# Transformer stack with adapter, ALiBi and paged attention and quantised feed-forward layer

A Trainium2 kernel in raw Bass, and a series of changes to it. Each change is traced through the code, then its result is given.

The kernel runs a stack of layers over 8 batch items of 128 tokens: an attention layer with per-item adapter weights, a routed low-rank feed-forward layer, two grouped attention layers (the second reading a paged key and value cache) and a quantised feed-forward layer. Each engine has its own instruction stream per layer, mostly a loop over items or over 64 (head, item) pairs, with two-slot buffers chosen by parity. SP and Pool load weights, inputs and cache rows. PE writes products and transposes into eight PSUM banks that ACT and DVE drain, mostly into one SBUF arena reused from layer to layer. Ordering between engines is by counted semaphores, and `Chain` adds a wait between dependent instructions of one engine.

## The inputs

The reference program's inputs, by name, type and shape:

~~~text
x: float32 [8, 128, 512]
itok_B_1_14: int32 [8]
itok_B_3_7: int32 [8]
itok_B_9_3973: int32 [8]
itok_Bx16_0_63: int32 [8, 16]
itok_B_207_1644: int32 [8]
L0_cond_weight: float32 [16, 512, 512]
L0_attn_Wq: float32 [512, 512]
L0_attn_Wk: float32 [512, 512]
L0_attn_Wv: float32 [512, 512]
L0_attn_Wo: float32 [512, 512]
L0_cond2_A: float32 [8, 512, 16]
L0_cond2_B: float32 [8, 16, 512]
L0_ffn_A_w: float32 [512, 512]
L0_ffn_B_w: float32 [512, 512]
L0_ffn_Wq_w: float32 [16, 512]
L0_ffn_keys: float32 [64, 16]
L1_cond_conv_w: float32 [1, 1, 5]
L1_attn_w_qkv: float32 [512, 6144]
L1_attn_w_o: float32 [4096, 512]
L1_cond2_Wq: float32 [4096, 512]
L1_cond2_Wk: float32 [1024, 512]
L1_cond2_Wv: float32 [1024, 512]
L1_cond2_Wo: float32 [512, 4096]
L1_cond2_q_norm_w: float32 [128]
L1_cond2_k_norm_w: float32 [128]
L1_cond2_k_cache: float32 [64, 32, 8, 128]
L1_cond2_v_cache: float32 [64, 32, 8, 128]
L1_ffn_gamma: float32 [512]
L1_ffn_beta: float32 [512]
L1_ffn_w1: float32 [512, 512]
L1_ffn_b1: float32 [512]
L1_ffn_w3: float32 [512, 512]
L1_ffn_b3: float32 [512]
~~~

## The kernel

This version passes the check below. Parts that the changes do not touch are left out, as marked.

~~~python
from contextlib import ExitStack
import numpy as np
import concourse.bass as bass
from concourse import mybir
ALU = mybir.AluOpType
ACT = mybir.ActivationFunctionType
AX = mybir.AxisListType.X
F32 = mybir.dt.float32
BF16 = mybir.dt.bfloat16
I32 = mybir.dt.int32
P = 128
B = 8
D = 512
KT = D // P
H0, HD0 = 32, 16
QUADS = H0 // 4
R0 = 16
NAD = 8
NEXP, ERANK = 64, 8
RDIM = 16
G, GH, HD = 8, 4, 128
ITEMS = G * B
QKV = (GH + 2) * HD
PAGE, SLOTS = 32, 16
CACHED = PAGE * SLOTS
NKEY = CACHED + P
HALF = NKEY // 2
CHUNKS = CACHED // P
TAPS = 5
NEG = -1e30
BIG = 3e38
MAGIC = 12582912.0
TWO_PI_HI, TWO_PI_MID, TWO_PI_LO = 6.28125, 0.0019354820251464844, -1.7484556025237907e-07
EPS_RMS, EPS_LN = 1e-6, 1e-5
CONST_COLS = {}
_at = 0
for _name, _n in (("ident", P), ("cos0", D), ("sin0", D), ("causal", P), ("hmask", 8), ("adapter", 1),
                  ("shift", TAPS * P), ("iota", D), ("invfreq", HD // 2), ("token", 1), ("inpage", 1),
                  ("kvhead", G * CHUNKS)):
    CONST_COLS[_name] = (_at, _at + _n)
    _at += _n
NCONST = _at
def shape_constants():
    p = np.arange(P)
    c = np.zeros((P, NCONST), np.float32)
    def put(name, v):
        a, b = CONST_COLS[name]
        c[:, a:b] = np.asarray(v, np.float32).reshape(P, b - a) if np.size(v) == P * (b - a) else v
# ... lines 49 to 51 left out
    put("cos0", np.tile(np.concatenate([np.cos(ang), np.cos(ang)], 1), (1, H0)))
    put("sin0", np.tile(np.concatenate([-np.sin(ang), np.sin(ang)], 1), (1, H0)))
# ... lines 54 to 57 left out
    put("iota", np.tile(np.arange(D), (P, 1)))
    put("invfreq", np.tile((1.0 / 10000.0 ** (np.arange(0, HD, 2, dtype=np.float32) / HD)).astype(np.float32), (P, 1)))
    put("token", p)
    put("inpage", (p % PAGE) * G)
    put("kvhead", np.tile(np.repeat(np.arange(G), CHUNKS), (P, 1)))
# ... lines 63 to 69 left out
class Chain:
    def __init__(self, eng, sem):
        self.eng, self.sem, self.n = eng, sem, 0
    def at(self, n):
        self.n = n
    def mark(self, ins):
        ins.then_inc(self.sem, 1)
        self.n = self.n + 1
        return self.n
    def link(self, ins, after=None):
        n = self.mark(ins)
        self.eng.wait_ge(self.sem, n)
        if after:
            after(self.eng)
def pick(ap, i, n=1):
    return ap[:, bass.ds(i, n), :].rearrange("p a b -> p (a b)")
def heads(ap, n):
    return ap.rearrange("p (h d) -> p h d", h=n)
def build(nc, T, phases=99):
    ctx = ExitStack()
    with ctx:
        def sb(name, shape, dt=F32):
            return ctx.enter_context(nc.sbuf_tensor(name, shape, dt))
        def sem(name):
            return ctx.enter_context(nc.semaphore(name))
        PS = ctx.enter_context(nc.psum_tensor("PS", [P, 8, 512], F32))
        def bank(k, n=512, a=0):
            return PS[:, k, a:a + n]
# ... lines 98 to 107 left out
        onehot = sb("onehot", [P, B])
        arena = sb("arena", [P, 27136])
        def area(a, n):
            return arena[:, a:a + n]
        s_const = sem("const_loaded")
        s_store = sem("output_stored")
        s_passed = sem("wait_passed")
        def apart(eng):
            eng.sem_inc(s_passed, 1)
        w0 = area(0, 4 * KT * D).rearrange("p (w t n) -> p w t n", w=4, t=KT)
        wc = area(8192, 2 * KT * D).rearrange("p (s t n) -> p s t n", s=2, t=KT)
        xs = area(12288, 2 * D).rearrange("p (s t n) -> p s t n", s=2, t=KT)
        yT = area(13312, D).rearrange("p (t n) -> p t n", t=KT)
        qrot = area(13824, 2 * D).rearrange("p (w n) -> p w n", w=2)
        rtmp = area(14848, D)
# ... lines 123 to 144 left out
        def sp_layer0(sp):
            sp.dma_start(consts[:], T["consts"]).then_inc(s_const, 16)
            sp.dma_start(ids[:], T["ids1"].unsqueeze(0)).then_inc(s_const, 16)
            for w, name in enumerate(("wq0", "wk0", "wv0", "wo0")):
                sp.dma_start(w0[:, w, :, :], T[name].rearrange("(t p) n -> p t n", p=P)).then_inc(s_const, 16)
            sp.dma_start(x_res[:], T["x"].rearrange("b s d -> s b d")).then_inc(s_const, 16)
            sp.wait_ge(s_const, 16 * NLOAD0)
            with sp.Fori(0, B // 2) as pair:
                for par in range(2):
                    b = 2 * pair + par
                    which = sp.value_load(ids[0:1, bass.ds(b, 1)], min_val=0, max_val=15)
                    sp.wait_ge(s_ymm, b)
                    sp.dma_start(wc[:, par, :, :].unsqueeze(1),
                                 T["wcT"][bass.ds(which, 1), :, :].rearrange("a (t p) n -> p a t n", p=P)
                                 ).then_inc(s_wc[par], 16)
                    sp.dma_start(xs[:, par, :, :].unsqueeze(1),
                                 T["xT"][bass.ds(b, 1), :, :].rearrange("a (t p) n -> p a t n", p=P)
                                 ).then_inc(s_wc[par], 16)
        def pe_layer0(pe):
            def y_product(b, par):
                pe.wait_ge(s_wc[par], 16 * (b - par) + 32)
                for t in range(KT):
                    for k in range(KT):
                        mm = pe.matmul(bank(7, P, t * P), wc[:, par, k, t * P:(t + 1) * P], xs[:, par, k, :],
                                       start=(k == 0), stop=(k == KT - 1))
                mm.then_inc(s_ymm, 1)
            def qkv(b):
                pe.wait_ge(s_y, b + 1)
# ... lines 173 to 176 left out
            def qk_transposes(b):
                for w in range(2):
                    pe.wait_ge(s_rot, 2 * b + w + 1)
                    for t in range(KT):
                        mm = pe.transpose(bank(5 + w, P, t * P), qrot[:, w, t * P:(t + 1) * P], ident)
                    mm.then_inc(s_qkT, 1)
            def scores(b, j, first=False):
                n = QUADS * b + j
                if not (first and j < 2):
                    pe.wait_ge(s_pr, n - 1)
                mmout = bank(j % 2)
                pe.matmul(mmout, qT0[:, j // 2, :],
                          kbd[:, j // 2, 4 * (j % 2):4 * (j % 2) + 4, :].rearrange("p h n -> p (h n)"),
                          start=True, stop=False)
                pe.matmul(mmout, identb[:], causalb[:], start=False, stop=True).then_inc(s_sc, 1)
# ... lines 192 to 206 left out
            def pe_v(b):
                return v0[:, vslot[0], :]
# ... lines 209 to 217 left out
            def step(b, par, first=False, last=False):
                vslot[0] = par
                pe.wait_ge(s_qT, b + 1)
                pe.wait_ge(s_kbd, b + 1)
                if not last:
                    if not first:
                        pe.wait_ge(s_oTc, b)
                    pe.wait_ge(s_v, b + 1)
                    y_product(b + 1, 1 - par)
                for j in range(QUADS):
                    scores(b, j, first)
                    if j == 2:
                        pe.wait_ge(s_v, b + 1)
                        if not first:
                            pe.wait_ge(s_x1, b)
                    if j >= 2:
                        weighted(b, j - 2, first)
                    if j == 3 and not last:
                        qkv(b + 1)
                weighted(b, QUADS - 2)
                weighted(b, QUADS - 1)
                if not last:
                    qk_transposes(b + 1)
                    pe.wait_ge(s_v, b + 2)
                out_product(b)
# ... lines 243 to 254 left out
        def dve_layer0(dve):
            ch = Chain(dve, s_dve0)
            def y_copy(b):
                dve.wait_ge(s_ymm, b + 1)
                dve.tensor_copy(yT.rearrange("p t n -> p (t n)"), bank(7)).then_inc(s_y, 1)
# ... lines 260 to 269 left out
            ROT = 3
# ... lines 271 to 294 left out
            PER_STEP = 2 * ROT + QUADS + 1
            def step(b, last=False):
                ch.at(2 * ROT + b * PER_STEP)
                if not last:
                    y_copy(b + 1)
                for j in range(QUADS):
                    row_max(b, j)
                    if j >= 2:
                        probT_copy(b, j - 2)
                    if j == 5 and not last:
                        rotate(b + 1, 0)
                    if j == 7 and not last:
                        rotate(b + 1, 1)
                probT_copy(b, QUADS - 2)
                probT_copy(b, QUADS - 1)
                o_scale(b)
                if not last:
                    k_masked(b + 1)
                add_out(b)
# ... lines 314 to 330 left out
            def exps(b, j, first=False):
                n = QUADS * b + j
                act.wait_ge(s_max, n + 1)
                if not (first and j < 2):
                    act.wait_ge(s_pT, n - 1)
                for h in range(4):
                    op = act.activation(prob[:, j % 2, h * P:(h + 1) * P], bank(j % 2, P, h * P), ACT.Exp,
                                        bias=nmax[:, j % 2, h:h + 1], scale=float(HD0) ** -0.5,
                                        accum_out=rsum[:, 4 * j + h:4 * j + h + 1])
                op.then_inc(s_pr, 1)
            def step(b, par, first=False, last=False):
                for j in range(QUADS):
                    exps(b, j, first)
                    if j == 5 and not last:
                        v_copy(b + 1, 1 - par)
                if not last:
                    qT_copy(b + 1)
                act.wait_ge(s_oT, b + 1)
                act.activation(oT.rearrange("p t n -> p (t n)"), bank(7), ACT.Copy).then_inc(s_oTc, 1)
# ... lines 350 to 391 left out
        NLOADF = 9
# ... lines 393 to 400 left out
        def pe_ffn(pe):
            def x_transposes(b):
                pe.wait_ge(s_xc, b + 1)
                for t in range(KT):
                    mm = pe.transpose(bank(0, P, t * P), xc[:, t * P:(t + 1) * P], ident)
                mm.then_inc(s_xcT, 1)
            def adapter_down(b):
                pe.wait_ge(s_xcTc, b + 1)
                for k in range(KT):
                    mm = pe.matmul(bank(1, P), loraB[:, k, :], xcT[:, k, :], start=(k == 0), stop=(k == KT - 1))
                mm.then_inc(s_dn, 1)
            def z_scores(b):
                pe.wait_ge(s_dnc, b + 1)
                pe.matmul(bank(3, NEXP), down, route, start=True, stop=True)
                pe.matmul(bank(2), down, up, start=True, stop=True).then_inc(s_zs, 1)
            def zg_transposes(b):
                pe.wait_ge(s_zg, b + 1)
                for t in range(KT):
                    mm = pe.transpose(bank(4, P, t * P), zg[:, t * P:(t + 1) * P], ident)
                mm.then_inc(s_zgT, 1)
            def ffn_out(b):
                pe.wait_ge(s_zgTc, b + 1)
                for k in range(KT):
                    mm = pe.matmul(bank(5), zgT[:, k, :], ffnB[:, k, :], start=(k == 0), stop=(k == KT - 1))
                mm.then_inc(s_fo, 1)
# ... lines 426 to 434 left out
                mm = pe.matmul(bank(2, NEXP), loraA[:, k, :], route_o[:, k, :], start=(k == 0), stop=(k == KT - 1))
            mm.then_inc(s_pre, 1)
            x_transposes(0)
            adapter_down(0)
            pe.wait_ge(s_prec, 3)
            z_scores(0)
            with pe.Fori(0, B - 1) as b:
                x_transposes(b + 1)
                zg_transposes(b)
                adapter_down(b + 1)
                pe.wait_ge(s_x2, b)
                ffn_out(b)
                z_scores(b + 1)
            zg_transposes(B - 1)
            pe.wait_ge(s_x2, B - 1)
            ffn_out(B - 1)
            pe.wait_ge(s_ym, 1)
            pe.wait_ge(s_conv, 1)
            pe.matmul(bank(6, B), convm[:], ymean, start=True, stop=True).then_inc(s_yc, 1)
        def dve_ffn(dve):
            ch = Chain(dve, s_dvef)
            def masked_down(b):
                dve.wait_ge(s_dn, b + 1)
                dve.tensor_scalar(down, bank(1, P), onehot[:, bass.ds(b, 1)], None, ALU.mult).then_inc(s_dnc, 1)
            def gates(b):
                dve.wait_ge(s_zs, b + 1)
                ch.link(dve.tensor_copy(sc0, bank(3, NEXP)), apart)
                ch.link(dve.max(top1, sc0), apart)
                dve.tensor_scalar(fsm[:, 0:1], top1[:, 0:1], -1.0, None, ALU.mult).then_inc(s_tm, 1)
                ch.link(dve.match_replace(sc1, top1, sc0, -BIG), apart)
                ch.link(dve.max(top2, sc1), apart)
                ch.link(dve.match_replace(sc2, top2, sc1, -BIG))
                ch.link(dve.tensor_tensor(esel, sc0, sc2, ALU.not_equal))
                dve.wait_ge(s_ex, b + 1)
                ch.link(dve.tensor_tensor_reduce(sc1, ex, esel, 1.0, 0.0, ALU.mult, ALU.add, fsm[:, 1:2]))
                ch.link(dve.reciprocal(fsm[:, 2:3], fsm[:, 1:2]))
                ch.link(dve.tensor_scalar(sc2, sc1, fsm[:, 2:3], 2.0, ALU.mult, ALU.mult))
            GATES = 9
            def z_gated(b):
                dve.tensor_tensor(heads(zg, NEXP), heads(bank(2), NEXP),
                                  sc2.unsqueeze(2).broadcast_to([P, NEXP, ERANK]), ALU.mult).then_inc(s_zg, 1)
            def add_ffn(b):
                dve.wait_ge(s_fo, b + 1)
                dve.tensor_tensor(pick(x_res, b), bank(5), pick(x_res, b), ALU.add).then_inc(s_x2, 1)
                dve.wait_ge(s_x2, b + 1)
                ch.link(dve.scalar_tensor_tensor(out=rtmp, in0=cst["iota"], scalar=small_f[:, bass.ds(B + b, 1)],
                                                 in1=pick(x_res, b), op0=ALU.is_lt, op1=ALU.mult,
# ... lines 482 to 495 left out
            dve.tensor_copy(up, bank(0)).then_inc(s_prec, 1)
            dve.tensor_copy(route_o.rearrange("p t n -> p (t n)"), bank(1, KT * NEXP)).then_inc(s_prec, 1)
            dve.wait_ge(s_pre, 2)
            dve.tensor_copy(route, bank(2, NEXP)).then_inc(s_prec, 1)
            masked_down(0)
            gates(0)
# ... lines 502 to 519 left out
        def act_ffn(act):
            def x_fixed(b):
                act.activation(xc, pick(x_res, b), ACT.Copy).then_inc(s_xc, 1)
            def xT_copy(b):
                act.wait_ge(s_xcT, b + 1)
                act.activation(xcT.rearrange("p t n -> p (t n)"), bank(0), ACT.Copy).then_inc(s_xcTc, 1)
            def router_exp(b):
                act.wait_ge(s_tm, b + 1)
                act.activation(ex, sc0, ACT.Exp, bias=fsm[:, 0:1]).then_inc(s_ex, 1)
            act.wait_ge(s_x1, B)
            x_fixed(0)
# ... lines 531 to 534 left out
            def items(b, last=False):
                xT_copy(b + 1)
                act.wait_ge(s_zgT, b + 1)
                act.activation(zgT.rearrange("p t n -> p (t n)"), bank(4), ACT.Copy).then_inc(s_zgTc, 1)
                if not last:
                    x_fixed(b + 2)
# ... lines 541 to 544 left out
            act.wait_ge(s_zgT, B)
            act.activation(zgT.rearrange("p t n -> p (t n)"), bank(4), ACT.Copy).then_inc(s_zgTc, 1)
            act.wait_ge(s_ym, 2)
            act.activation(egate, egate, ACT.Exp).then_inc(s_eg, 1)
        hb = ftmp[:, 0:2 * D].rearrange("p (s n) -> p s n", s=2)
        class Turn:
            def __init__(self, name, gate, ready, count):
                self.gate, self.ready, self.count = gate, ready, count
                self.s_h, self.s_T, self.s_c = sem(f"{name}_fixed"), sem(f"{name}_transposed"), sem(f"{name}T_copied")
            def act(self, act):
                act.wait_ge(self.ready, self.count)
                with act.Fori(0, B // 2) as pair:
                    for par in range(2):
                        b = 2 * pair + par
                        act.wait_ge(self.s_T, 2 * pair)
                        if self.gate is None:
                            op = act.activation(hb[:, par, :], pick(x_res, b), ACT.Copy)
                        else:
                            op = act.activation(hb[:, par, :], pick(x_res, b), ACT.Copy,
                                                scale=self.gate[:, bass.ds(b, 1)])
                        op.then_inc(self.s_h, 1)
            def pe(self, pe):
                with pe.Fori(0, B // 2) as pair:
                    for par in range(2):
                        b = 2 * pair + par
                        pe.wait_ge(self.s_h, b + 1)
                        pe.wait_ge(self.s_c, 2 * pair)
                        for t in range(KT):
                            mm = pe.transpose(bank(par, P, t * P), hb[:, par, t * P:(t + 1) * P], ident)
                        mm.then_inc(self.s_T, 1)
            def dve(self, dve):
                with dve.Fori(0, B // 2) as pair:
                    for par in range(2):
                        b = 2 * pair + par
                        dve.wait_ge(self.s_T, b + 1)
                        dve.tensor_copy(pick(xT_all, b), bank(par)).then_inc(self.s_c, 1)
        turn1 = Turn("h1", gate8, s_g8, 1)
        w_qkv = area(0, 2 * KT * QKV).rearrange("p (s t n) -> p s t n", s=2, t=KT)
# ... lines 583 to 610 left out
        PSF = PS[:].rearrange("p k n -> p (k n)")
        QB = 4 * 512
# ... lines 613 to 617 left out
        s_seed, s_root, s_chp = sem("norm_guesses"), sem("norm_factors"), sem("pool_chain")
        def seed(eng, ch, y, x, tmp):
            ch.link(eng.tensor_scalar(tmp.bitcast(I32), x.bitcast(I32), 1, None, ALU.logical_shift_right))
            return eng.tensor_scalar(y.bitcast(I32), tmp.bitcast(I32), -1.0, 1597463007.0, ALU.mult, ALU.add)
        def refine(ch, eng, y, x, tmp):
            for it in range(3):
                ch.link(eng.tensor_tensor(tmp, y, y, ALU.mult))
                ch.link(eng.tensor_tensor(tmp, tmp, x, ALU.mult), apart)
                ch.link(eng.tensor_scalar(tmp, tmp, -0.5, 1.5, ALU.mult, ALU.add))
                op = eng.tensor_tensor(y, y, tmp, ALU.mult)
                if it < 2:
                    ch.link(op)
            return op
        REFINE = 11
        class Attention:
            def __init__(self, name, wqkv, wo, paged, acc):
                self.wqkv, self.wo, self.paged, self.acc = wqkv, wo, paged, acc
                self.nkey = NKEY if paged else P
                self.nkc = self.nkey // P
                self.ns = GH if paged else 1
                def s(what):
                    return sem(f"{name}_{what}")
# ... lines 640 to 652 left out
            def sp(self, sp, before_w, before_x):
                def weights(g, slot):
                    sp.dma_start(w_qkv[:, bass.ds(slot, 1), :, :].rearrange("p s t n -> p s (t n)"),
                                 self.wqkv[bass.ds(g, 1), :, :, :].rearrange("g p t n -> p g (t n)")
                                 ).then_inc(self.s_w, 16)
                    sp.dma_start(w_out[:, bass.ds(slot, 1), :, :].rearrange("p s t n -> p s (t n)"),
                                 self.wo[bass.ds(g, 1), :, :, :].rearrange("g p h n -> p g (h n)")
                                 ).then_inc(self.s_w, 16)
                def x_item(i, b):
                    sp.wait_ge(self.s_kv, i)
                    sp.dma_start(xi.rearrange("p t n -> p (t n)").unsqueeze(1),
                                 xT_all[:, bass.ds(b, 1), :]).then_inc(self.s_x, 16)
                before_w(sp)
                weights(0, 0)
                before_x(sp)
                with sp.Fori(0, G - 1) as g:
                    x_item(g * B, 0)
                    x_item(g * B + 1, 1)
                    sp.wait_ge(self.s_acc, g * B)
                    weights(g + 1, (g + 1) % 2)
                    with sp.Fori(2, B) as b:
                        x_item(g * B + b, b)
                with sp.Fori(0, B) as b:
                    x_item((G - 1) * B + b, b)
            def pe(self, pe, ready):
                nkc = self.nkc
                def project(i, par):
                    g = i // B
                    slot = g % 2
                    pe.wait_ge(self.s_w, 32 * (g + 1))
                    pe.wait_ge(self.s_x, 16 * (i + 1))
                    for k in range(KT):
                        mm = pe.matmul(bank(4), xi[:, k, :], w_qkv[:, bass.ds(slot, 1), k, 0:GH * HD].rearrange("p s n -> p (s n)"),
                                       start=(k == 0), stop=(k == KT - 1))
                    mm.then_inc(self.s_q, 1)
                    for k in range(KT):
                        mm = pe.matmul(bank(5, 2 * HD), xi[:, k, :],
                                       w_qkv[:, bass.ds(slot, 1), k, GH * HD:QKV].rearrange("p s n -> p (s n)"),
                                       start=(k == 0), stop=(k == KT - 1))
                    mm.then_inc(self.s_kv, 1)
                    if self.paged:
                        pe.wait_ge(s_k[par], 16 * CHUNKS * ((i - par) // 2 + 1))
                        for c in range(CHUNKS):
                            mm = pe.transpose(bank(6, P, c * P), kcache[:, par, c, :], ident)
                        mm.then_inc(self.s_kcT, 1)
                def turn_qk(i):
                    pe.wait_ge(self.s_rot, i + 1)
                    if self.paged:
                        pe.wait_ge(self.s_kcTc, i + 1)
                    pe.transpose(bank(6, P), qk[:, GH * P:], ident)
                    for h in range(GH):
                        mm = pe.transpose(bank(7, P, h * P), qk[:, h * P:(h + 1) * P], ident)
                    mm.then_inc(self.s_qkT, 1)
                def scores(i, par, hs):
                    if not self.paged:
                        hs = range(GH) if hs[0] == 0 else ()
                    if 0 in hs:
                        pe.wait_ge(self.s_qkTc, i + 1)
                        if self.paged:
                            pe.wait_ge(self.s_kcTc, i + 1)
                    for h in hs:
                        if self.paged:
                            if h >= 2:
                                pe.wait_ge(self.s_max, 4 * i + h - 1)
                            for half in range(2):
                                mm = pe.matmul(bank(2 * (h % 2) + half, HALF), qT[:, h * P:(h + 1) * P],
                                               kT[:, half * HALF:(half + 1) * HALF], start=True, stop=True)
                            mm.then_inc(self.s_sc, 1)
                        else:
                            mm = pe.matmul(bank(par, P, h * P), qT[:, h * P:(h + 1) * P], kT[:, 0:P],
                                           start=True, stop=True)
                            if h == GH - 1:
                                mm.then_inc(self.s_sc, 1)
# ... lines 726 to 744 left out
                def attend(i, par):
                    if self.paged:
                        pe.wait_ge(s_v2[par], 16 * CHUNKS * ((i - par) // 2 + 1))
                    transpose_probs(i, 0)
                    for c in range(1, nkc):
                        transpose_probs(i, c)
                        weigh(i, par, c - 1)
                    weigh(i, par, nkc - 1)
# ... lines 753 to 760 left out
                    for h in range(GH):
                        mm = pe.matmul(bank(6), ohT[:, h, :], w_out[:, bass.ds(slot, 1), h, :].rearrange("p s n -> p (s n)"),
                                       start=(h == 0), stop=(h == GH - 1))
                    mm.then_inc(self.s_out, 1)
                def step(i, par, last=False):
                    if self.paged or last:
                        pe.wait_ge(self.s_acc, i)
                    if not last:
                        project(i + 1, 1 - par)
                        if self.paged:
                            pe.wait_ge(self.s_kcTc, i + 2)
                        pe.wait_ge(self.s_qkf, i + 2)
                        pe.wait_ge(self.s_vc, i + 2)
                        if not self.paged:
                            pe.wait_ge(self.s_acc, i)
                    attend(i, par)
                    if not last:
                        turn_qk(i + 1)
                    out_turn(i)
                    if not last:
                        scores(i + 1, 1 - par, (0, 1))
                    out(i)
                    if not last:
                        scores(i + 1, 1 - par, (2, 3))
                ready(pe)
                project(0, 0)
                turn_qk(0)
                scores(0, 0, (0, 1))
                scores(0, 0, (2, 3))
                with pe.Fori(0, ITEMS // 2 - 1) as pair:
                    for par in range(2):
                        step(2 * pair + par, par)
                step(ITEMS - 2, 0)
                step(ITEMS - 1, 1, last=True)
            def dve(self, dve, ready):
                ch = Chain(dve, self.s_ch)
                nkc = self.nkc
                def rotate(i):
                    b = i % B
                    hh = HD // 2
                    for w, (a, n) in enumerate(((0, GH), (GH * P, 1))):
                        dve.wait_ge(self.s_vc if w else self.s_sqq, i + 1)
                        src = heads(PSF[:, QB + a:QB + a + n * P], n)
                        tmp = heads(swapped[:, a:a + n * P], n)
# ... lines 805 to 817 left out
                def norm_k(i):
                    dve.wait_ge(s_root, i + 1)
                    ch.mark(dve.tensor_scalar(nsc[:, 0:GH], rs5[:, 0:GH], -1.0, None, ALU.mult))
                    dve.tensor_scalar(qk[:, GH * P:], qk[:, GH * P:], rs5[:, GH:GH + 1], float(HD) ** 0.5,
                                      ALU.mult, ALU.mult).then_inc(self.s_rot, 1)
                def softmax_max(i, par, hs):
                    if self.paged:
                        if hs[0] == 0:
                            dve.wait_ge(s_mask, i + 1)
                        for h in hs:
                            dve.wait_ge(self.s_sc, 4 * i + h + 1)
                            apart(dve)
                            dve.tensor_tensor_reduce(
                                pr[:, h * NKEY:(h + 1) * NKEY].rearrange("p (a n) -> p a n", a=2),
                                PS[:, 2 * (h % 2):2 * (h % 2) + 2, 0:HALF],
                                keymask[:, par, :].rearrange("p (a n) -> p a n", a=2),
                                nsc[:, h:h + 1], BIG, ALU.add, ALU.min, nm[:, h:h + 1]).then_inc(self.s_max, 1)
                    elif hs[0] == 0:
                        dve.wait_ge(self.s_sc, i + 1)
# ... lines 837 to 842 left out
                def probsT_copies(i):
                    for c in range(0, nkc, 2):
                        dve.wait_ge(self.s_pT, nkc * i + c + 1)
                        if c >= 2:
                            dve.wait_ge(self.s_pv, nkc * i + c - 1)
                        dve.tensor_copy(prT[:, 0, :], bank(6)).then_inc(self.s_pTv, 1)
                def o_scale(i):
                    dve.wait_ge(self.s_pv, nkc * (i + 1))
                    ch.link(dve.reciprocal(ri[:, 0:GH], rs_[:, 0:GH]))
                    dve.tensor_tensor(heads(oh, GH), heads(bank(4), GH),
                                      ri[:, 0:GH].unsqueeze(2).broadcast_to([P, GH, P]), ALU.mult).then_inc(self.s_o, 1)
                def add(i):
                    b = i % B
                    dve.wait_ge(self.s_out, i + 1)
                    dve.tensor_tensor(pick(self.acc, b), bank(6), pick(self.acc, b), ALU.add).then_inc(self.s_acc, 1)
                per = (9 + 1 if self.paged else 2) + 1
                def step(i, par, last=False):
                    if not last and self.paged:
                        rotate(i + 1)
                    probsT_copies(i)
                    if not last and self.paged:
                        norm_k(i + 1)
                    o_scale(i)
                    if not last:
                        softmax_max(i + 1, 1 - par, (0, 1))
                    add(i)
                    if not last:
                        softmax_max(i + 1, 1 - par, (2, 3))
# ... lines 871 to 884 left out
            def act(self, act, ready):
                nkc = self.nkc
                def inputs(i, par):
                    if self.paged:
                        act.wait_ge(self.s_q, i + 1)
                        act.activation(square[:, 0:GH * P], bank(4), ACT.Square).then_inc(self.s_sqq, 1)
                    act.wait_ge(self.s_kv, i + 1)
                    if self.paged:
                        act.activation(square[:, GH * P:], bank(5, P), ACT.Square).then_inc(self.s_sq, 1)
                        act.activation(vkeys[:, par, nkc - 1, :], bank(5, P, P), ACT.Copy).then_inc(self.s_vc, 1)
                        act.wait_ge(self.s_kcT, i + 1)
                        act.activation(kT[:, 0:CACHED], bank(6), ACT.Copy).then_inc(self.s_kcTc, 1)
                    else:
                        act.activation(qk, PSF[:, QB:QB + 5 * P], ACT.Copy).then_inc(self.s_rot, 1)
                        act.wait_ge(self.s_rot, i + 1)
                        act.activation(vkeys[:, par, nkc - 1, :], bank(5, P, P), ACT.Copy).then_inc(self.s_vc, 1)
                def qk_copies(i):
                    act.wait_ge(self.s_qkT, i + 1)
                    act.activation(kT[:, self.nkey - P:self.nkey], bank(6, P), ACT.Copy)
                    act.activation(qT, bank(7), ACT.Copy).then_inc(self.s_qkTc, 1)
                def exps(i, hs):
                    for h in hs:
                        if self.paged:
                            act.wait_ge(self.s_max, 4 * i + h + 1)
                            act.activation(pr[:, h * NKEY:(h + 1) * NKEY], pr[:, h * NKEY:(h + 1) * NKEY], ACT.Exp,
                                           bias=nm[:, h:h + 1], scale=-1.0,
                                           accum_out=rs_[:, h:h + 1]).then_inc(self.s_pr, 1)
                        else:
                            act.wait_ge(self.s_max, i + 1)
                            op = act.activation(pr[:, h * P:(h + 1) * P], pr[:, h * P:(h + 1) * P], ACT.Exp,
                                                bias=nm[:, h:h + 1], scale=float(HD) ** -0.5,
                                                accum_out=rs_[:, h:h + 1])
                            if h == GH - 1:
                                op.then_inc(self.s_pr, 1)
                def probsT_copies(i):
                    for c in range(1, nkc, 2):
                        act.wait_ge(self.s_pT, nkc * i + c + 1)
                        if c >= 2:
                            act.wait_ge(self.s_pv, nkc * i + c - 1)
                        act.activation(prT[:, 1, :], bank(7), ACT.Copy).then_inc(self.s_pTa, 1)
                def step(i, par, last=False):
                    if not last:
                        inputs(i + 1, 1 - par)
                    probsT_copies(i)
                    if not last:
                        qk_copies(i + 1)
                    act.wait_ge(self.s_oT, i + 1)
                    act.activation(ohT.rearrange("p h n -> p (h n)"), bank(5), ACT.Copy).then_inc(self.s_oTc, 1)
                    if not last:
                        exps(i + 1, (0, 1, 2, 3))
                ready(act)
                inputs(0, 0)
                qk_copies(0)
                exps(0, (0, 1, 2, 3))
                with act.Fori(0, ITEMS // 2 - 1) as pair:
                    for par in range(2):
                        step(2 * pair + par, par)
                step(ITEMS - 2, 0)
                step(ITEMS - 1, 1, last=True)
        attn1 = Attention("attn1", T["wqkv1"], T["wo1"], False, x_res)
        def sp_attn1(sp):
            def before_x(sp):
                sp.wait_ge(s_x2, B)
                sp.dma_start(bigbuf, T["alibi"]).then_inc(s_alibi, 16)
                sp.wait_ge(turn1.s_c, B)
            attn1.sp(sp, lambda sp: sp.wait_ge(s_x1, B), before_x)
        attn2 = Attention("attn2", T["wqkv2"], T["wo2"], True, acc2)
# ... lines 952 to 963 left out
        def dve_tables(dve):
# ... lines 965 to 971 left out
            hh = HD // 2
            dve.wait_ge(attn1.s_acc, ITEMS)
            ch.link(dve.tensor_tensor(angle0.rearrange("p (b n) -> p b n", b=B), pos[:].unsqueeze(2).broadcast_to([P, B, hh]),
                                      cst["invfreq"].unsqueeze(1).broadcast_to([P, B, hh]), ALU.mult))
            for w in range(2):
# ... lines 977 to 984 left out
                if w:
                    ch.link(dve.tensor_scalar(angle[:, w, :], angle[:, w, :], float(np.pi / 2), None, ALU.add))
                dve.tensor_scalar(angle[:, w, :], angle[:, w, :], 3.1415925, -3.1415925, ALU.min, ALU.max).then_inc(s_ang, 1)
            dve.wait_ge(s_trig, 1)
            trig = angle.rearrange("p w (b n) -> p w b n", b=B)
# ... lines 990 to 1004 left out
        def pool_paged(pool):
            def keys(n, par, first=False):
                b, g = n % B, n // B
                if not first:
                    pool.wait_ge(attn2.s_kcT, n - 1)
                    pool.wait_ge(s_v2[par], 16 * CHUNKS * ((n - par) // 2))
                pool.tensor_tensor(rows[:, par, :].unsqueeze(1), row0[:, bass.ds(b, 1), :],
                                   kvhead[:, bass.ds(g, 1), :],
                                   ALU.add).then_inc(s_row, 1)
                pool.wait_ge(s_row, n + 1)
                apart(pool)
                for c in range(CHUNKS):
                    pool.indirect_dma_start(out=kcache[:, par, c, :], out_offset=None, in_=T["kcache"],
                                            in_offset=bass.IndirectOffsetOnAxis(ap=rows[:, par, c:c + 1], axis=0)
                                            ).then_inc(s_k[par], 16)
                if not first:
                    pool.wait_ge(attn2.s_max, 4 * (n - 1))
                pool.tensor_copy(clen1[:, par:par + 1], clen[:, bass.ds(b, 1)]).then_inc(s_len1, 1)
                pool.wait_ge(s_len1, n + 1)
                apart(pool)
                pool.tensor_scalar(keymask[:, par, 0:CACHED], cst["iota"], clen1[:, par:par + 1], NEG,
                                   ALU.is_ge, ALU.mult).then_inc(s_mask, 1)
            def values(n, par, first=False):
                if not first:
                    pool.wait_ge(attn2.s_pv, attn2.nkc * (n - 1))
                    apart(pool)
                for c in range(CHUNKS):
                    pool.indirect_dma_start(out=vkeys[:, par, c, :], out_offset=None, in_=T["vcache"],
                                            in_offset=bass.IndirectOffsetOnAxis(ap=rows[:, par, c:c + 1], axis=0)
                                            ).then_inc(s_v2[par], 16)
            ch = Chain(pool, s_chp)
            pool.wait_ge(attn1.s_acc, ITEMS)
            pool.wait_ge(s_row0, 2)
            pool.wait_ge(s_set, 1)
# ... lines 1039 to 1058 left out
        def sp_attn2(sp):
            attn2.sp(sp, lambda sp: sp.wait_ge(attn1.s_acc, ITEMS), lambda sp: sp.wait_ge(turn2.s_c, B))
        wnat = area(0, 2 * KT * D).rearrange("p (w t n) -> p w t n", w=2, t=KT)
        wq16 = area(4096, KT * D // 2).bitcast(BF16).rearrange("p (t n) -> p t n", t=KT)
# ... lines 1063 to 1086 left out
        def hbank(k):
            return bank(k).bitcast(BF16)[:, 0:D]
# ... lines 1089 to 1117 left out
        def dve_quant(dve):
            ch = Chain(dve, s_che)
            dve.wait_ge(s_fi, 16 * 6)
            ch.link(dve.memset(ones, 1.0))
            def scale(dst, src):
                ch.link(dve.tensor_reduce(dst, src, AX, ALU.max, apply_absolute_value=True))
                ch.link(dve.tensor_scalar(dst, dst, 1.0 / 127.0, 1e-8, ALU.mult, ALU.max))
            def quantise(dst, src, per_step, tmp):
                ch.link(dve.tensor_scalar(tmp, src, per_step, MAGIC, ALU.mult, ALU.add))
                ch.link(dve.tensor_scalar(tmp, tmp, MAGIC, 127.0, ALU.subtract, ALU.min))
                return dve.tensor_scalar(dst, tmp, -127.0, None, ALU.max)
            for w in range(2):
                scale(wsc[:, 8 * w:8 * w + KT], wnat[:, w, :, :])
                ch.link(dve.reciprocal(wsc[:, 8 * w + KT:8 * w + 2 * KT], wsc[:, 8 * w:8 * w + KT]))
                for t in range(KT):
                    n = KT * w + t
                    step = wsc[:, 8 * w + t:8 * w + t + 1]
                    if n:
                        dve.wait_ge(s_wr, n)
                    dve.tensor_scalar(diag, ident, step, None, ALU.mult).then_inc(s_wd, 1)
                    if n >= KT:
                        dve.wait_ge(s_wqT, n - KT + 1)
# ... lines 1140 to 1144 left out
                                    ).then_inc(s_wqTc, 1)
                dve.wait_ge(s_wr, KT * (w + 1))
                ch.link(dve.tensor_copy(wrow[:, w, :], bank(w)))
            def norm(b):
                st, mv, rstd = lst[:, 0, 0:6], lst[:, 0, 8:10], lst[:, 0, 10:11]
                h = hf[:, 0, :]
                ch.link(dve.bn_stats(st, pick(acc2, b)), apart)
                ch.link(dve.bn_aggr(mv, st))
                ch.link(dve.tensor_scalar(mv[:, 1:2], mv[:, 1:2], EPS_LN, None, ALU.add))
                seed(dve, ch, rstd, mv[:, 1:2], lst[:, 0, 11:12]).then_inc(s_var, 1)
                dve.wait_ge(s_rstd, b + 1)
                ch.link(dve.tensor_scalar(h, pick(acc2, b), mv[:, 0:1], rstd, ALU.subtract, ALU.mult))
                ch.link(dve.tensor_tensor(h, h, lnrow[:, 0, :], ALU.mult))
                ch.link(dve.tensor_tensor(h, h, lnrow[:, 1, :], ALU.add))
# ... lines 1159 to 1169 left out
            PER = 7 + 2 * 5 + 2 + 1
            start = ch.n
            with dve.Fori(0, B) as b:
# ... lines 1173 to 1178 left out
                ch.link(dequantise(b, 1))
                dve.tensor_tensor(pick(x_res, b), hf[:, 1, :], pick(x_res, b), ALU.add).then_inc(s_fin, 1)
                dve.wait_ge(s_fin, b + 1)
        def act_quant(act):
            with act.Fori(0, B) as b:
                act.wait_ge(s_hT, 2 * b + 1)
                act.activation(hT16[:, 0, :], hbank(4), ACT.Copy).then_inc(s_hTc, 1)
                act.wait_ge(s_act, b + 1)
                act.activation(hf[:, 1, :], hf[:, 1, :], ACT.Gelu).then_inc(s_gelu, 1)
                act.wait_ge(s_hT, 2 * b + 2)
                act.activation(hT16[:, 1, :], hbank(5), ACT.Copy).then_inc(s_hTc, 1)
        s_var, s_rstd = sem("variance"), sem("ln_factor")
        def pool_quant(pool):
# ... lines 1192 to 1196 left out
        def sp_store(sp):
            if phases == 3:
                sp.wait_ge(attn2.s_acc, ITEMS)
                sp.dma_start(T["out"].rearrange("b s d -> s b d"), acc2).then_inc(s_store, 16)
                sp.wait_ge(s_store, 16)
# ... lines 1202 to 1275 left out
def kernel(**inputs):
# ... lines 1277 to 1280 left out
    T = {k: nc.dram_tensor(f"in_{k}", a.shape, mybir.dt.from_np(a.dtype), kind="ExternalInput").ap()
         for k, a in arrays.items()}
    T["out"] = nc.dram_tensor("out_x", (B, P, D), F32, kind="ExternalOutput").ap()
# ... lines 1284 to 1289 left out
    def grouped(q, k, v):
        q, k, v = q.reshape(KT, P, G, GH * HD), k.reshape(KT, P, G, HD), v.reshape(KT, P, G, HD)
        return c(np.concatenate([q, k, v], 3).transpose(2, 1, 0, 3))
# ... lines 1293 to 1323 left out
~~~

## The check

Each version is built for the chip and then run in the instruction-level simulator with its race detector on. The run must end, and the outputs must be finite and agree with the reference within bounds. A version can fail by a data race (a PSUM bank conflict among them), a semaphore race, a deadlock, NaN or inf, wrong values, a read of memory that it has not written, or a refusal by the build. The simulator fills memory that was never written with NaN and refuses most reads of bytes that still belong to an earlier tile.

## Change 1, to the kernel above

~~~diff
--- before.py
+++ after.py
@@ -81,6 +81,9 @@
         self.eng.wait_ge(self.sem, n)
         if after:
             after(self.eng)
+def wait(eng, sem, n):
+    if not isinstance(n, int) or n > 0:
+        eng.wait_ge(sem, n)
 def pick(ap, i, n=1):
     return ap[:, bass.ds(i, n), :].rearrange("p a b -> p (a b)")
 def heads(ap, n):
@@ -149,17 +152,20 @@
                 sp.dma_start(w0[:, w, :, :], T[name].rearrange("(t p) n -> p t n", p=P)).then_inc(s_const, 16)
             sp.dma_start(x_res[:], T["x"].rearrange("b s d -> s b d")).then_inc(s_const, 16)
             sp.wait_ge(s_const, 16 * NLOAD0)
-            with sp.Fori(0, B // 2) as pair:
+            def adapter(b, par):
+                which = sp.value_load(ids[0:1, bass.ds(b, 1)], min_val=0, max_val=15)
+                wait(sp, s_ymm, b - 1)
+                sp.dma_start(wc[:, par, :, :].unsqueeze(1),
+                             T["wcT"][bass.ds(which, 1), :, :].rearrange("a (t p) n -> p a t n", p=P)
+                             ).then_inc(s_wc[par], 16)
+                sp.dma_start(xs[:, par, :, :].unsqueeze(1),
+                             T["xT"][bass.ds(b, 1), :, :].rearrange("a (t p) n -> p a t n", p=P)
+                             ).then_inc(s_wc[par], 16)
+            adapter(0, 0)
+            adapter(1, 1)
+            with sp.Fori(1, B // 2) as pair:
                 for par in range(2):
-                    b = 2 * pair + par
-                    which = sp.value_load(ids[0:1, bass.ds(b, 1)], min_val=0, max_val=15)
-                    sp.wait_ge(s_ymm, b)
-                    sp.dma_start(wc[:, par, :, :].unsqueeze(1),
-                                 T["wcT"][bass.ds(which, 1), :, :].rearrange("a (t p) n -> p a t n", p=P)
-                                 ).then_inc(s_wc[par], 16)
-                    sp.dma_start(xs[:, par, :, :].unsqueeze(1),
-                                 T["xT"][bass.ds(b, 1), :, :].rearrange("a (t p) n -> p a t n", p=P)
-                                 ).then_inc(s_wc[par], 16)
+                    adapter(2 * pair + par, par)
         def pe_layer0(pe):
             def y_product(b, par):
                 pe.wait_ge(s_wc[par], 16 * (b - par) + 32)
@@ -764,7 +770,7 @@
                     mm.then_inc(self.s_out, 1)
                 def step(i, par, last=False):
                     if self.paged or last:
-                        pe.wait_ge(self.s_acc, i)
+                        wait(pe, self.s_acc, i)
                     if not last:
                         project(i + 1, 1 - par)
                         if self.paged:
@@ -772,7 +778,7 @@
                         pe.wait_ge(self.s_qkf, i + 2)
                         pe.wait_ge(self.s_vc, i + 2)
                         if not self.paged:
-                            pe.wait_ge(self.s_acc, i)
+                            wait(pe, self.s_acc, i)
                     attend(i, par)
                     if not last:
                         turn_qk(i + 1)
@@ -787,7 +793,9 @@
                 turn_qk(0)
                 scores(0, 0, (0, 1))
                 scores(0, 0, (2, 3))
-                with pe.Fori(0, ITEMS // 2 - 1) as pair:
+                step(0, 0)
+                step(1, 1)
+                with pe.Fori(1, ITEMS // 2 - 1) as pair:
                     for par in range(2):
                         step(2 * pair + par, par)
                 step(ITEMS - 2, 0)
~~~

The change adds a `wait` helper that omits waits for zero, has `sp_layer0` load adapters on `s_ymm` at `b - 1` rather than `b`, and peels two attention steps from the PE loop. Two things are to be checked: whether each refill of `wc` and `xs` starts only after `y_product(b - 2)` has read that slot, and whether the peeled `step` calls and the shortened loop cover every item once.

`adapter(b, par)` fills `wc[:, par]` and `xs[:, par]`, whose last reader is `y_product(b - 2)`. That product raises `s_ymm` once, on its final matmul, and the Trainium skill's TensorE page says that matmuls complete in program order. `wait(sp, s_ymm, b - 1)` therefore passes once products 0 to `b - 2` have read their slots. Items 0 and 1 would wait for -1 and 0, which `wait` omits, and no earlier item used their slots. Items 2 to 7 wait for 1 to 6. Each item adds 32 to `s_wc[par]`, and a refill follows the product that waited for the slot's previous 32, so the counts of two items never mix.

`ITEMS` is 64, so `pe.Fori(1, ITEMS // 2 - 1)` runs `pair` from 1 to 30 and covers items 2 to 61. `step(0, 0)` and `step(1, 1)` come before it, and items 62 and 63 after it. The parity is `i % 2` throughout. The only `s_acc` wait left out is the one for 0, which any semaphore value meets. Each item is stepped once, in order.

Verdict: it passes the check.

Result: the version passed the check.

## Change 2, to the kernel above

~~~diff
--- before.py
+++ after.py
@@ -30,7 +30,7 @@
 NEG = -1e30
 BIG = 3e38
 MAGIC = 12582912.0
-TWO_PI_HI, TWO_PI_MID, TWO_PI_LO = 6.28125, 0.0019354820251464844, -1.7484556025237907e-07
+TWO_PI_HI, TWO_PI_MID, TWO_PI_LO = 6.28125, 0.0019350051879882812, 3.019916e-07
 EPS_RMS, EPS_LN = 1e-6, 1e-5
 CONST_COLS = {}
 _at = 0
~~~

The change replaces the middle and low parts of the three-part split of 2π, leaving `TWO_PI_HI` as it was. Two things are to be checked: whether the three constants still sum to 2π as closely as the range reduction in `dve_tables` needs, and whether the turn count times `TWO_PI_MID` is exact enough in fp32 for `angle` to keep its accuracy.

`TWO_PI_HI` stays 6.28125. Adding the new middle part 0.0019350051879882812 gives 6.28318500518798828, and adding 3.019916e-07 gives 6.28318530717958828, within 2e-15 of 2π. The fp32 spacing near 3e-07 is about 2.8e-14, so storing `TWO_PI_LO` as an fp32 immediate adds at most 1.4e-14. Over 4096 turns that is about 6e-11, against an fp32 spacing of 2.4e-07 for an angle near π. The sum is as close as the reduction can use.

The new `TWO_PI_MID` equals 2029 × 2^-20, an 11-bit significand. The old one equals 4059 × 2^-21, which needs 12 bits. An fp32 significand has 24 bits, so the new product with an integer turn count is exact below 8192 turns, where the old one was exact below 4096. Every count that the old product represented exactly is still exact. `TWO_PI_HI` is 201/32, 8 bits, and unchanged.

The printed clamp to ±3.1415925 still bounds `angle` after the reduction, and no wait or buffer is altered, so the rotary tables keep their accuracy.

Verdict: it passes the check.

Result: the version passed the check.

## Change 3, to the kernel above

~~~diff
--- before.py
+++ after.py
@@ -896,11 +896,9 @@
                         act.activation(kT[:, 0:CACHED], bank(6), ACT.Copy).then_inc(self.s_kcTc, 1)
                     else:
                         act.activation(qk, PSF[:, QB:QB + 5 * P], ACT.Copy).then_inc(self.s_rot, 1)
-                        act.wait_ge(self.s_rot, i + 1)
                         act.activation(vkeys[:, par, nkc - 1, :], bank(5, P, P), ACT.Copy).then_inc(self.s_vc, 1)
-                def qk_copies(i):
                     act.wait_ge(self.s_qkT, i + 1)
-                    act.activation(kT[:, self.nkey - P:self.nkey], bank(6, P), ACT.Copy)
+                    act.activation(kT[:, self.nkey - P:self.nkey], bank(5, P, 2 * HD), ACT.Copy)
                     act.activation(qT, bank(7), ACT.Copy).then_inc(self.s_qkTc, 1)
                 def exps(i, hs):
                     for h in hs:
@@ -927,14 +925,13 @@
                         inputs(i + 1, 1 - par)
                     probsT_copies(i)
                     if not last:
-                        qk_copies(i + 1)
+                        exps(i + 1, (0,))
                     act.wait_ge(self.s_oT, i + 1)
                     act.activation(ohT.rearrange("p h n -> p (h n)"), bank(5), ACT.Copy).then_inc(self.s_oTc, 1)
                     if not last:
-                        exps(i + 1, (0, 1, 2, 3))
+                        exps(i + 1, (1, 2, 3))
                 ready(act)
                 inputs(0, 0)
-                qk_copies(0)
                 exps(0, (0, 1, 2, 3))
                 with act.Fori(0, ITEMS // 2 - 1) as pair:
                     for par in range(2):
@@ -1012,7 +1009,6 @@
                                    kvhead[:, bass.ds(g, 1), :],
                                    ALU.add).then_inc(s_row, 1)
                 pool.wait_ge(s_row, n + 1)
-                apart(pool)
                 for c in range(CHUNKS):
                     pool.indirect_dma_start(out=kcache[:, par, c, :], out_offset=None, in_=T["kcache"],
                                             in_offset=bass.IndirectOffsetOnAxis(ap=rows[:, par, c:c + 1], axis=0)
@@ -1021,7 +1017,6 @@
                     pool.wait_ge(attn2.s_max, 4 * (n - 1))
                 pool.tensor_copy(clen1[:, par:par + 1], clen[:, bass.ds(b, 1)]).then_inc(s_len1, 1)
                 pool.wait_ge(s_len1, n + 1)
-                apart(pool)
                 pool.tensor_scalar(keymask[:, par, 0:CACHED], cst["iota"], clen1[:, par:par + 1], NEG,
                                    ALU.is_ge, ALU.mult).then_inc(s_mask, 1)
             def values(n, par, first=False):
~~~

The change moves the `kT` and `qT` copies into `inputs`, reads the new key from bank 5, starts one exponential earlier, and drops a `s_rot` wait and two `apart` calls. Two things are to be checked: whether the `s_qkT` wait in `inputs(i + 1)` can be met before `probsT_copies(i)` runs, and whether bank 5 columns 256 to 383 hold the key that `turn_qk` transposed.

In `attn1`, `nkc` is 1, so ACT's `range(1, nkc, 2)` is empty and the `s_qkT` wait in `inputs(i + 1)` holds back no copy that `attend(i)` needs. In `attn2`, `nkc` is 5: ACT's copies of chunks 1 and 3 stand behind that wait, while PE raises `s_qkT` only after `attend(i)`. That is a second fault, but `attn2` loads its weights only once `attn1.s_acc` reaches 64.

`turn_qk` still transposes the key into `bank(6, P)`, while ACT now reads columns 256 to 383 of bank 5. `project` writes only columns 0 to 255 there, so `kT` never receives the key. The bank is also written by `out_turn(i)`, whose transposed outputs ACT copies to `ohT` after `s_oT`.

In `step(i)`, PE runs `turn_qk(i + 1)` and then `out_turn(i)`. The last wait in front of ACT's read is for `s_qkT`, raised before `out_turn(i)`; its `s_oT` wait comes later. `s_qkTc`, raised after the read, is awaited in `scores(i + 1, ...)`, past `out_turn(i)`. PE's write and ACT's read of bank 5 are unordered, a collision by the Trainium skill's PSUM page, met before any output is compared.

Verdict: it fails with a data race.

Result: the version failed with a data race.

~~~text
PsumBankConflict: PSUM bank conflict (core 0): Activation READ(PS) and the earlier PE WRITE(PS) both use PSUM bank 5, partitions 0-31, and nothing orders them: the earlier instruction is PE instruction #1223 and engine Activation is only synchronized with PE instructions through #1219. Two engines may not access one 2048-byte PSUM bank within the same 32-partition quadrant at the same time, reads included and whether or not their bytes overlap (here partitions 0-127 on PE and 0-127 on Activation): the bank is one single-ported RAM per partition and the hardware does not arbitrate. On trn2 the NEFF runs to completion and NRT reports TRAINIUM_NC_ERROR_TYPE_PSUM_COLLISION (NRT_EXEC_COMPLETED_WITH_ERR, code 1004), a colliding read can return corrupted data and a colliding Activation or DVE write is mostly dropped; measured for every pairing of a PE write, an Activation read or write and a DVE read or write in one block, clean across quadrants and across banks. Order the two with a semaphore wait, or put them on different banks. (neuron-cc's scheduler fences such pairs, in a pass concourse does not run; Tile serializes the accesses to each PSUM bank.)
[cut]
~~~
